# A change to a kernel

A Trainium2 kernel in raw Bass. Each change is traced through the code before it is run; then its result is given, and at the end why.

## The inputs

From the reference program:

~~~python
kernel_name = 'mk_decoder_postln_d1_seqx_r4_0fdf3f'
~~~

The reference program's inputs, by name, type and shape:

~~~text
x: float32 [8, 512, 256]
ctx_512: float32 [8, 1024, 128]
L0_attn_W_qkv: float32 [256, 3072]
L0_attn_RF: float32 [16, 64, 64]
L0_attn_W_out: float32 [1024, 256]
L0_attn_b_out: float32 [256]
L0_xattn_Wk: float32 [256, 256]
L0_xattn_bk: float32 [256]
L0_xattn_Wq: float32 [256, 256]
L0_xattn_bq: float32 [256]
L0_xattn_Wv: float32 [256, 256]
L0_xattn_bv: float32 [256]
L0_xattn_Wck: float32 [128, 256]
L0_xattn_bck: float32 [256]
L0_xattn_Wcq: float32 [256, 256]
L0_xattn_bcq: float32 [256]
L0_xattn_Wcv: float32 [128, 256]
L0_xattn_bcv: float32 [256]
L0_xattn_Wp: float32 [256, 256]
L0_xattn_bp: float32 [256]
L0_ffn_gate_w: float32 [8, 256]
L0_ffn_gate_b: float32 [8]
L0_ffn_w1: float32 [8, 1024, 256]
L0_ffn_b1: float32 [8, 1024]
L0_ffn_w2: float32 [8, 256, 1024]
L0_ffn_b2: float32 [8, 256]
~~~

## The kernel

This version passes the check below. Parts that the changes do not touch are left out, as marked.

~~~python
import numpy as np
import concourse.bass as bass
from concourse import mybir
from contextlib import ExitStack
F32 = mybir.dt.float32
F32R = mybir.dt.float32r
BF16 = mybir.dt.bfloat16
I32 = mybir.dt.int32
U32 = mybir.dt.uint32
ALU = mybir.AluOpType
ACT = mybir.ActivationFunctionType
AX = mybir.AxisListType
P = 128
B, T, C = 8, 512, 256
NT = T // P
KC = C // P
LH, LD = 16, 64
LR = LH * LD
NPAIR = LH // 2
QUAD = 32
NQ = P // QUAD
XH, XD = 16, 16
TC_, CC = 1024, 128
NTC = TC_ // P
E, HID = 8, 1024
NHC = HID // P
LN_EPS = 1e-5
STAB = 1e-6
# ... lines 29 to 36 stand in the diff
VW = XD + 1
# ... lines 38 to 48 stand in the diff
    ("kf2", "A", 1, ("qf3",)), ("rank", "D", 0, ("x2T",)), ("kf3", "A", 3, ("kf1",))]
NQF = 4
NJ = len(JOBS)
JN = {name: n for n, (name, _, _, _) in enumerate(JOBS)}
WHO = {name: who for name, who, _, _ in JOBS}
# ... lines 54 to 77 stand in the diff
NU = NSELF + NTC
E_COLS = [512, 512, 256] + [BANK] * NTC
NMU = 2 * NT + len(MAX_SELF)
# ... lines 81 to 103 stand in the diff
        while maxima and (count or maxima[0][0] == "row"):
            count -= maxima[0][0] == "max"
            taken.append(maxima.pop(0))
        return taken
    order = []
    for name, part, count in FIRST_PARTS:
# ... lines 110 to 135 stand in the diff
def reciprocals_later():
    order = [e for e in ORDER if e[0] in ("max", "turn")]
    for p in range(PAIRS - 1):
        at = order.index(("turn", p, 0))
# ... lines 140 to 143 left out
RING = [e for e in ORDER if e[0] in ("max", "row", "turn")]
RING_AT = {e: n for n, e in enumerate(RING)}
NRING, NRED = len(RING), sum(e[0] == "max" for e in RING) + 1
LAST_TURN = ("turn", PAIRS - 1, 0)
RED_AT = {e: sum(f[0] == "max" or f == LAST_TURN for f in RING[:n + 1]) for n, e in enumerate(RING)}
NEXP = PAIRS * NU
TILE = 128
TH = TILE // P
# ... lines 152 to 160 left out
def decoder(nc, x, xT, ctxT, wqkT, wv_l, rf, w_out, b_out, wk, bk, wq, bq, wv, bv, wck, bck, wcq, bcq,
# ... lines 162 to 165 left out
    with ctx:
        ident = ctx.enter_context(nc.sbuf_tensor("ident", [P, P], F32))
# ... lines 168 to 172 left out
        with nc.sbuf_tensor("w2s", [P, E * NHC * C], F32) as w2s, \
                nc.sbuf_tensor("w1s0", [P, KC, HID], F32) as w1s0, nc.sbuf_tensor("w1s1", [P, KC, HID], F32) as w1s1:
            pass
        w1s = [w1s0, w1s1]
        attentions(nc, x, xT, ctxT, wqkT, wv_l, rf, w_out, b_out, wk, bk, wq, bq, wv, bv, wck, bck,
                   wcq, bcq, wcv, bcv, wp, bp, gate_wT, gate_b, w2T, ident_d, mask_qk, mask_kq, sel_d, fold_d,
                   tri_d, iota_d, number_d, ident, eid, w2s, w1s, b1s, w1T, b1p, s_moved, s_w2, s_w, xs, nb)
        experts(nc, ident, eid, w2s, w1s, b1s, s_moved, s_w2, s_w, xs, w1T, b1p, b2, out)
# ... lines 181 to 221 stand in the diff
        rowno = sb("rowno", [P, 1], I32)
        rowin = sb("rowin", [P, 1], I32)
# ... lines 224 to 232 left out
        bias_c = sb("bias_c", [P, 4, KC])
# ... lines 234 to 240 left out
        ctxT_s = sb("ctxT_s", [P, TC_])
        phiq = big_a[:].rearrange("p (j t) -> p j t", j=NPAIR)
# ... lines 243 to 249 stand in the diff
        kvh = sb("kvh", [P, NPAIR, LD])
        ksbd = sb("ksbd", [P, NPAIR * QUAD + 4])
# ... lines 252 to 254 left out
        mv = sb("mv", [P, 4, NT])
# ... lines 256 to 268 stand in the diff
        y_s = sb("y_s", [P, NT, C])
# ... lines 270 to 289 left out
        prior = sb("prior", [P, E + 1, E])
        first = sb("first", [P, E + 1])
# ... lines 292 to 301 left out
        ps = [ctx.enter_context(nc.psum_tensor(f"ps{i}", [P, 2 * BANK], F32)) for i in range(4)]
        eslot = [ps[2], ps[3]]
        mbank = [ps[0][:, 0:BANK], ps[0][:, BANK:2 * BANK], ps[1][:, 0:BANK]]
# ... lines 305 to 313 left out
        s_wprod = sem("s_wprod")
# ... lines 315 to 321 stand in the diff
        s_act = sem("s_act")
        s_dve = sem("s_dve")
# ... lines 324 to 337 stand in the diff
        s_av = sem("s_av")
# ... lines 339 to 347 left out
        s_pace = sem("s_pace")
        s_held = sem("s_held")
# ... lines 350 to 355 left out
        def cur(b, per, k):
            return b * per + (per + k)
# ... lines 358 to 366 left out
        def _(sp):
# ... lines 368 to 375 stand in the diff
            rf_v = rf.rearrange("(j a) d r -> a d j r", a=2)
# ... lines 377 to 394 left out
            for s in range(2):
                for a in range(2):
                    for a2 in range(2):
                        half = SWAP[s] ^ a2
# ... lines 399 to 413 left out
            for q in range(NQ):
                for dup in range(2):
                    for half in range(2):
                        row, head = q * QUAD + 4 * dup + 2 * half, 2 * (half * NQ + q)
                        sp.dma_start(sel_f[row:row + 2], sel_d[head:head + 2]).then_inc(s_sel, 16)
# ... lines 419 to 512 stand in the diff
                sp.dma_start(w2s[:, e * NHC * C:(e + 1) * NHC * C].rearrange("p (k c) -> p k c", k=NHC),
                             w2T[e].rearrange("(k p) c -> p k c", p=P)).then_inc(s_w2, 16)
            sp.wait_ge(s_dve, N_DVE * (nb + 1))
# ... lines 516 to 520 left out
        @block.gpsimd
# ... lines 522 to 527 stand in the diff
            pool.wait_ge(s_setup, 4)
            xs_rows = xs.rearrange("t r c -> (t r) c")
            def first_sum():
                nc.gpsimd.tensor_tensor(psum01, phik[:, 0, :], phik[:, 1, :], ALU.add).then_inc(s_psum, 1)
# ... lines 532 to 534 left out
            with pool.Fori(0, nb) as b:
                pool.wait_ge(s_x, (b + 1) * 32)
                pool.wait_ge(s_dve, cur(b, N_DVE, DVE_AT["proj1"] - N_DVE))
# ... lines 538 to 540 left out
                pool.wait_ge(s_tile, cur(b, NJ, JN["attn1"] + 1))
                pool.sem_inc(s_past, 1)
                nc.gpsimd.memset(vca[:, :, :, XD:VW], 1.0).then_inc(s_vone, 1)
                pool.wait_ge(s_ln, cur(b, 2, 1))
# ... lines 545 to 555 stand in the diff
                    pool.sem_inc(s_past, 1)
                    for j, col in EXP_SELF[n]:
                        block = es[:, k % ERING, :].rearrange("p (a c) -> p a c", a=HB)[:, :, col:col + P]
# ... lines 559 to 561 left out
                def results(p):
# ... lines 563 to 568 left out
                    rows = sums_of()
# ... lines 570 to 587 left out
        def _(pe):
            mm, tr = nc.tensor.matmul, nc.tensor.transpose
# ... lines 590 to 617 left out
            def job(b, name, fill, act=None, dve=None, hold=False):
                fill(ready(b, name, act, dve, hold)).then_inc(s_tile, 1)
            def part(b, name, n, fill):
                last = fill(ready(b, name) if n == 0 else ps[SLOT[name]], (n,))
                if n == PARTS[name] - 1:
                    last.then_inc(s_tile, 1)
            def ring_slot(b, entry):
                n = RING_AT[entry]
# ... lines 626 to 632 stand in the diff
                        pe.wait_ge(s_red, cur(b, NRED, RED_AT[former]))
                return mbank[n % MBANKS]
            def max_unit(b, p, m):
# ... lines 636 to 650 stand in the diff
                        last = mm(pb[:, col:col + w], hq[i][at, t * P:(t + 1) * P], hk[i][at, 0:w], start=True, stop=True)
                else:
                    t, half = divmod(n, 2)
                    last = mm(pb, hq[i][at, T + t * P:T + (t + 1) * P],
                              hk[i][at, T + half * BANK:T + (half + 1) * BANK], start=True, stop=True)
                last.then_inc(s_ring, 1)
# ... lines 657 to 688 stand in the diff
                    pe.wait_ge(s_vone, b + 1)
# ... lines 690 to 692 left out
                if own:
                    pe.wait_ge(s_cut, cur(b, PAIRS * NSELF, p * NSELF + n + 1))
# ... lines 695 to 697 left out
                for j, col in (EXP_SELF[n] if own else [(n - NSELF, 0)]):
                    first = j if own else 0
                    for f in range(2):
# ... lines 701 to 703 left out
                        for a in range(HB):
# ... lines 705 to 708 left out
                            row = (f * HB + a) * ZW
# ... lines 710 to 712 left out
            def turn_results(b, p):
                pb = ring_slot(b, ("turn", p, 0))
                pe.wait_ge(s_keep, cur(b, PAIRS, p + 1))
                for w in range(2):
                    for c in range(2):
                        col = (w * 2 + c) * P
# ... lines 719 to 752 left out
            with pe.Fori(0, nb) as b:
# ... lines 754 to 878 left out
                def rows(src, w, tiles=range(NT)):
# ... lines 880 to 936 left out
                def rank(t):
# ... lines 938 to 941 left out
                    for i in range(NT):
                        last = mm(t[:, NT * E:(NT + 1) * E], ones[:], onehot[:, i], start=i == 0, stop=i == NT - 1)
                    return last
                job(b, "rank", rank, dve="gate")
# ... lines 946 to 952 stand in the diff
            def relu_q(i, t):
# ... lines 954 to 960 left out
            act.sem_inc(s_act, N_ACT)
            with act.Fori(0, nb) as b:
                def full(name):
                    act.wait_ge(s_tile, cur(b, NJ, JN[name] + 1))
                    if name in HALF:
                        return ps[SLOT[name]][:, HALF[name] * BANK:(HALF[name] + 1) * BANK]
# ... lines 967 to 984 stand in the diff
                                     ACT.Copy).then_inc(s_act, 1)
                for k in range(2):
                    t = full(f"m{k}")
                    nc.scalar.activation(m_s[:, 4 * k:4 * k + 4, :], t[:].rearrange("p (a c) -> p a c", a=4),
                                         ACT.Copy).then_inc(s_act, 1)
                for k in range(2):
# ... lines 991 to 1018 stand in the diff
                    act.wait_ge(s_av, cur(b, NEXP, k + 1 - ERING))
                    nc.scalar.activation(es[:, k % ERING, :].rearrange("p (a c) -> p a c", a=HB)[:, :, 0:w],
                                         eslot[k % 2][:].rearrange("p (a c) -> p a c", a=HB)[:, :, 0:w],
                                         ACT.Exp, scale=SCALE).then_inc(s_exp, 1)
                def keep(p):
                    act.wait_ge(s_av, cur(b, NEXP, (p + 1) * NU))
# ... lines 1025 to 1033 left out
                for kind, p, n in ORDER:
# ... lines 1035 to 1039 left out
                        exp_unit(p, n)
                    elif kind == "keep":
# ... lines 1042 to 1062 stand in the diff
                nc.scalar.activation(x1T[:], t[:].rearrange("p (c t) -> p c t", c=KC), ACT.Copy).then_inc(s_act, 1)
                for i in range(2, NT):
                    relu_k(i, full(f"kf{i}")).then_inc(s_act, 1)
        @block.vector
        def _(dve):
            v = nc.vector
            steps = [0]
# ... lines 1070 to 1072 left out
            dve.sem_inc(s_max, PAIRS)
            dve.sem_inc(s_ys, PAIRS)
# ... lines 1075 to 1081 stand in the diff
            v.memset(ones[:], 1.0)
# ... lines 1083 to 1102 left out
            v.tensor_copy(upto[:, 0:B * NT], iota[:])
            v.tensor_scalar(upto[:, B * NT:NTILE], iota[:, 0:NTILE - B * NT], float(B * NT), None, ALU.add)
# ... lines 1105 to 1119 stand in the diff
            v.tensor_tensor(bp_bc[:], ps[0][:, 0:C], bp_bc[:], ALU.add).then_inc(s_fold, 1)
            dve.wait_ge(s_fold, 2)
            dve.sem_inc(s_dve, N_DVE)
            def other_sums(psums):
                v.tensor_tensor(psum23, phik[:, 2, :], phik[:, 3, :], ALU.add).then_inc(s_psum, 1)
                dve.wait_ge(s_psum, psums)
                v.tensor_tensor(psum01, psum01, psum23, ALU.add).then_inc(s_psum, 1)
            dve.wait_ge(s_relu, 2 * NQF)
            other_sums(2)
            with dve.Fori(0, nb) as b:
# ... lines 1130 to 1133 left out
                def full(name):
                    dve.wait_ge(s_tile, cur(b, NJ, JN[name] + 1))
                    if name in HALF:
                        return ps[SLOT[name]][:, HALF[name] * BANK:(HALF[name] + 1) * BANK]
                    return ps[SLOT[name]]
                t = full("ksum")
                kcols = ksbd[:, 0:2 * (P + 2)].rearrange("p (h w) -> p h w", h=2)
                for a in range(2):
                    for dup in range(2):
                        col, part = 4 * dup + a, slice(a * LD, (a + 1) * LD)
                        last = v.tensor_copy(kcols[part, :, col:col + (NQ - 1) * QUAD + 1:QUAD],
                                             t[part, 0:NPAIR].rearrange("p (h c) -> p h c", h=2))
                last.then_inc(s_dve, 1)
                t = full("norm")
                step(v.tensor_scalar(den[:], t[:, 0:T], STAB, None, ALU.add))
# ... lines 1149 to 1166 stand in the diff
                def residual(name, half, apart=C):
                    t = full(name)
                    i = slice(2 * half, 2 * half + 2)
                    v.tensor_tensor(r_s[:, i, :], t[:, 0:2 * apart].rearrange("p (i c) -> p i c", i=2)[:, :, 0:C], xb[:, i, :],
                                    ALU.add).then_inc(s_dve, 1)
                    dve.wait_ge(s_dve, cur(b, N_DVE, DVE_AT[name]))
# ... lines 1173 to 1179 left out
                residual("attn1", 1, BANK)
                dve.wait_ge(s_sent, b + 1)
# ... lines 1182 to 1195 stand in the diff
                        dve.sem_inc(s_held, 1)
# ... lines 1197 to 1214 stand in the diff
                def last_results():
# ... lines 1216 to 1218 left out
                    dve.wait_ge(s_ring, cur(b, NRING, s + 1))
# ... lines 1220 to 1224 left out
                    rows = sums_of()
# ... lines 1226 to 1285 left out
def layer_norm_steps(v, step, src, dst, stats, mv, nwt, nwi, done, n=NT):
# ... lines 1287 to 1304 left out
        last = v.tensor_scalar(dst[:, i, :], src[:, i, :], mv[:, 0, i:i + 1], y0[:, i:i + 1],
                               ALU.subtract, ALU.mult)
# ... lines 1307 to 1312 left out
def experts(nc, ident, eid, w2s, w1s, b1s, s_moved, s_w2, s_w, xs, w1T, b1p, b2, out):
    ctx = ExitStack()
    with ctx:
        def sb(name, shape, dt=F32):
            return ctx.enter_context(nc.sbuf_tensor(name, shape, dt))
        def sem(name):
            return ctx.enter_context(nc.semaphore(name))
# ... lines 1320 to 1335 left out
        py = [ctx.enter_context(nc.psum_tensor(f"py{i}", [P, TH, 512], F32)) for i in range(2)]
        s_pace = sem("e_pace")
# ... lines 1338 to 1355 left out
        def _(sp):
# ... lines 1357 to 1376 left out
        def _(pool):
# ... lines 1378 to 1400 left out
            ROWS = TH * 16
# ... lines 1402 to 1415 left out
        def _(pe):
            mm, tr = nc.tensor.matmul, nc.tensor.transpose
# ... lines 1418 to 1456 left out
        def _(act):
# ... lines 1458 to 1478 left out
        def _(dve):
            v = nc.vector
            steps = [0]
# ... lines 1482 to 1505 left out
def kernel(**inputs):
# ... lines 1507 to 1522 left out
    at = np.arange(P)
# ... lines 1524 to 1538 left out
    for name in _ORDER:
        arrays[f"in_{name}"] = c(a[name])
        args.append(nc.dram_tensor(f"in_{name}", a[name].shape, mybir.dt.from_np(a[name].dtype), kind="ExternalInput").ap())
    args.append(nc.dram_tensor("out_0", (B, T, C), F32, kind="ExternalOutput").ap())
# ... lines 1543 to 1545 left out
~~~

## The check

Each version is built for the chip and then run in the instruction-level simulator with its race detector on. The run must end, and the outputs must be finite and agree with the reference within bounds. A version can fail by a data race, a semaphore race, a deadlock, NaN or inf, wrong values, a read of memory that it has not written, or a refusal by the build. The simulator fills memory that was never written with NaN and refuses most reads of bytes that still belong to an earlier tile.

## Change 1, to the kernel above

~~~diff
--- before.py
+++ after.py
@@ -29,8 +29,9 @@
 SCALE = float(1.0 / np.sqrt(XD))
 NEG = -1e30
 LOWEST = -3.0e38
-HROW = 4 * XD
-MROW = HROW // NT
+ROWS = 2 * XD
+MAXROW = 1
+MCOLS = 2 * 2 * NT
 ZW = 32
 HG = 2
 HP = P // HG
@@ -38,11 +39,11 @@
 RW = XD + 1
 JOBS = [
     ("g0", "A", 0, ("rank",)), ("ksum", "D", 1, ("kf2",)), ("norm", "D", 2, ("gate",)), ("g1", "A", 3, ("kf3",)),
-    ("bc0", "D", 0, ("g0",)), ("bc1", "D", 1, ("ksum",)), ("kc0", "B", 2, ("norm",)), ("kv", "A", 3, ("g1",)),
+    ("bc0", "D", 0, ("g0",)), ("bc1", "D", 1, ("ksum",)), ("kc0", "A", 2, ("norm",)), ("kv", "A", 3, ("g1",)),
     ("bc2", "D", 0, ("bc0",)), ("bc3", "D", 1, ("bc1",)), ("m0", "A", 2, ("kc0",)), ("m1", "A", 3, ("kv",)),
     ("attn0", "D", 0, ("bc2",)), ("attn1", "D", 1, ("bc3",)), ("vc0", "A", 2, ("m0",)), ("vc1", "A", 3, ("m1",)),
-    ("kc1", "B", 0, ("attn0",)), ("x1a", "A", 1, ("attn1",)), ("x1b", "D", 1, ("attn1",)), ("qc0", "B", 2, ("vc0",)), ("q0", "B", 3, ("vc1",)),
-    ("k0", "B", 0, ("kc1",)), ("v", "A", 2, ("qc0",)), ("qc1", "A", 3, ("q0",)), ("q1", "A", 3, ("q0",)),
+    ("kc1", "A", 0, ("attn0",)), ("x1a", "A", 1, ("attn1",)), ("x1b", "D", 1, ("attn1",)), ("qc0", "D", 2, ("vc0",)), ("q0", "A", 3, ("vc1",)),
+    ("k0", "D", 0, ("kc1",)), ("v", "A", 2, ("qc0",)), ("qc1", "A", 3, ("q0",)), ("q1", "A", 3, ("q0",)),
     ("k1", "A", 2, ("v",)), ("qf0", "A", 3, ("qc1", "q1")), ("qf1", "A", 2, ("k1",)),
     ("qf2", "A", 2, ()), ("yT", "A", 3, ()), ("proj0", "D", 0, ()), ("proj1", "D", 0, ()), ("qf3", "A", 1, ()),
     ("kf0", "A", 2, ("qf2",)), ("kf1", "A", 3, ("yT",)), ("x2T", "A", 0, ("proj0", "proj1")), ("gate", "D", 2, ("kf0",)),
@@ -54,24 +55,18 @@
 SLOT = {name: slot for name, _, slot, _ in JOBS}
 FORMER = {name: former for name, _, _, former in JOBS}
 HALF = {"x1a": 0, "x1b": 1, "qc1": 0, "q1": 1, "proj0": 0, "proj1": 1}
-ACT_AT = {name: sum(who in "AB" for _, who, _, _ in JOBS[:n + 1]) for name, n in JN.items()}
-DVE_AT = {name: sum(who in "DB" for _, who, _, _ in JOBS[:n + 1]) for name, n in JN.items()}
+ACT_AT = {name: sum(who == "A" for _, who, _, _ in JOBS[:n + 1]) for name, n in JN.items()}
+DVE_AT = {name: sum(who == "D" for _, who, _, _ in JOBS[:n + 1]) for name, n in JN.items()}
 N_ACT, N_DVE = ACT_AT["kf3"], DVE_AT["kf3"]
-STAGED = {"kc0": (0, 0, ("qc1", "q1")), "kc1": (1, 0, ("q0", "k1")), "qc0": (0, 0, ("kc0",)), "q0": (1, 0, ("kc1",)),
-          "k0": (0, T, ("kc0",)), "qc1": (0, 0, ("qc0",)), "q1": (0, T, ("k0",)), "k1": (1, T, ("kc1",))}
-POOL_LOW = ("qc1", "q1", "k1")
-LAST_STAGED = ("q0", "qc1", "q1", "k1")
-ST = {n: 16 * (2 if n[0] == "q" else 1) for n in STAGED}
+STAGED = ("kc0", "kc1", "qc0", "q0", "k0", "qc1", "q1", "k1")
 HB = 2
 PAIRS = XH // HB
-SLOTS = 5
-EARLY = 2
+SLOTS = 4
+LEAD = SLOTS - 1
 BANK = 512
-NEARC, NEAR = 4 * 16, 8 * 16
-CROSS_AT = {p: sum(16 if q == 0 else 32 for q in range(p % SLOTS, p + 1, SLOTS)) for p in range(PAIRS)}
-SELF_AT = {p: sum(0 if q == 0 else 32 for q in range(p % SLOTS, p + 1, SLOTS)) for p in range(PAIRS)}
-CROSS = [max(CROSS_AT[p] for p in range(i, PAIRS, SLOTS)) for i in range(SLOTS)]
-SELF = [max(SELF_AT[p] for p in range(i, PAIRS, SLOTS)) for i in range(SLOTS)]
+LOAD = 2 * 16
+LANDED = {p: 2 * LOAD * (p // SLOTS + 1) for p in range(PAIRS)}
+EACH = 2 * LOAD * (PAIRS // SLOTS)
 MAX_SELF = [[(3, 0)], [(2, 0), (0, 384)], [(1, 0)]]
 EXP_SELF = [[(0, 0)], [(1, 0), (3, 384)], [(2, 0)]]
 NSELF = len(EXP_SELF)
@@ -81,23 +76,24 @@
 MBANKS = 3
 MAXES = NMU * HB
 ERING = 4
-AHEAD = 6
+AHEAD = 10
 ROW_AFTER = 4
-BEHIND = 4
+FIRST_ROW = 2
+BEHIND = 3
 LATER = 2
 SWAP = (0, 1)
 def head_half(j, a):
     half = a ^ SWAP[j % 4 // 2]
     return slice(half * LD, (half + 1) * LD)
 FIRST_PARTS = [("v", 1, 3), ("qc1", 0, 3), ("q1", 0, 3), ("k1", 0, 3),
-               ("qf0", 0, 4), ("qf0", 1, 4), ("qf1", 0, 4), ("qf1", 1, 4)]
+               ("qf0", 0, 4), ("qf0", 1, 4), ("qf1", 0, 4), ("qf1", 1, 3)]
 PARTS = {"v": 2, "qf0": 2, "qf1": 2, "qf2": 2, "qf3": 2, "kf2": 2}
 def heads_order():
     maxima = []
     for p in range(PAIRS):
         maxima += [("max", p, m) for m in range(MAXES)]
     for p in range(PAIRS):
-        at = maxima.index(("max", p, MAXES - 1)) + 1 + (ROW_AFTER if p + 1 < PAIRS else 0)
+        at = maxima.index(("max", p, MAXES - 1)) + 1 + (FIRST_ROW if p == 0 else ROW_AFTER if p + 1 < PAIRS else 0)
         maxima.insert(at, ("row", p, 0))
     def take(count):
         taken = []
@@ -110,26 +106,25 @@
         order += take(count)
         order.append(("part", name, part))
     order += take(MAXES + AHEAD - sum(count for _, _, count in FIRST_PARTS))
-    turns, late = [], []
+    turns, held = [], []
     steps = PAIRS * NU
-    for k in range(0, steps + BEHIND, 2):
+    for k in range(steps + BEHIND):
+        if k < steps:
+            order.append(("exp", *divmod(k, NU)))
         order += take(HB)
-        weighed = late + [m for m in (k - BEHIND, k - BEHIND + 1) if m >= 0]
-        late = []
-        if turns:
-            order.append(turns.pop())
-        for m in weighed:
-            if m % NU == 0 and m and order[-1] == ("keep", m // NU - 1, 0):
-                late.append(m)
-                continue
+        kept = order[-1][0] == "keep" or order[-1 - HB][0] == "keep" or order[-1 - HB - 1][0] == "keep"
+        if k >= BEHIND:
+            held.append(k - BEHIND)
+        if held and held[0] % NU == 0 and held[0] and kept and k + 1 < steps + BEHIND:
+            continue
+        for m in held:
             order.append(("weigh", *divmod(m, NU)))
+            if m % NU == 0 and turns:
+                order.append(turns.pop())
             if m % NU == NU - 1:
                 order.append(("keep", m // NU, 0))
                 turns.append(("turn", m // NU, 0))
-        order += take(HB)
-        order += [("exp", *divmod(m, NU)) for m in (k, k + 1) if m < steps]
-        order += [("weigh", *divmod(m, NU)) for m in late]
-        late = []
+        held = []
     assert not maxima
     return order + [("part", "qf2", 0)] + turns + [("part", "qf2", 1)]
 ORDER = heads_order()
@@ -181,41 +176,34 @@
 def attentions(nc, x, xT, ctxT, wqkT, wv_l, rf, w_out, b_out, wk, bk, wq, bq, wv, bv, wck, bck,
                wcq, bcq, wcv, bcv, wp, bp, gate_wT, gate_b, w2T, ident_d, mask_qk, mask_kq, sel_d, fold_d,
                tri_d, iota_d, number_d, ident, eid, w2s, w1s, b1s, w1T, b1p, s_moved, s_w2, s_w, xs, nb):
-    scr_k = {name: nc.dram_tensor(f"scr_{name}", [PAIRS, HB, XD, 2, w], F32, kind="Internal").ap()
-             for name, w in (("k", T), ("kc", TC_))}
-    scr_q = {name: nc.dram_tensor(f"scr_{name}", [PAIRS, HB, XD, 2, 2, T], F32, kind="Internal").ap()
-             for name in ("q", "qc")}
     ctx = ExitStack()
     with ctx:
         def sb(name, shape, dt=F32):
             return ctx.enter_context(nc.sbuf_tensor(name, shape, dt))
         def sem(name):
             return ctx.enter_context(nc.semaphore(name))
-        hk = [sb(f"hk{i}", [P, T + TC_], F32R) for i in range(SLOTS - 1)]
-        hq = [sb(f"hq{i}", [P, 2 * T], F32R) for i in range(SLOTS - 1)]
+        hk = [sb(f"hk{i}", [P, T + TC_]) for i in range(SLOTS)]
+        hq = [sb(f"hq{i}", [P, 2 * T]) for i in range(SLOTS)]
         va = sb("va", [P, NT, XH, VW])
-        mrow = [sb(f"mrow{i}", [P, T], F32R) for i in range(2)]
-        mpad = sb("mpad", [P, P])
+        mrow = [sb(f"mrow{i}", [MCOLS, P]) for i in range(2)]
+        mpad = [sb(f"mpad{i}", [P, MCOLS]) for i in range(2)]
         zt = sb("zt", [P, 2 * NT * HB, VW])
-        sb("spare", [P, (NT - 1) * P - 2 * NT * HB * VW])
         wq_s = sb("wq_s", [P, KC, C])
         wk_s = sb("wk_s", [P, KC, C])
         wcq_s = sb("wcq_s", [P, KC, C])
         wv_s = sb("wv_s", [P, KC, C])
         with nc.sbuf_tensor("den", [P, T], F32) as den, nc.sbuf_tensor("rhi", [P, T], F32R) as rhi, \
-                nc.sbuf_tensor("rT", [P, T], F32R) as rT:
+                nc.sbuf_tensor("rT", [P, T], F32R) as rT, nc.sbuf_tensor("ahead_c", [P, 912], F32), \
+                nc.sbuf_tensor("big_c", [P, 4 * LR], F32) as big_c:
             pass
-        with nc.sbuf_tensor("whole", [P, len(POOL_LOW), T], F32) as whole:
-            pass
-        hk.append(sb("hk4", [P, T + TC_], F32R))
-        with nc.sbuf_tensor("big_c", [P, 4 * LR], F32) as big_c:
-            pass
+        es = sb("es", [P, ERING, HB * BANK])
         vca = sb("vca", [P, NTC, XH, VW])
-        es = sb("es", [P, ERING, HB * BANK])
+        sb("behind_c", [P, 160])
         big_a = sb("big_a", [P, NPAIR * T])
         with nc.sbuf_tensor("big_b", [P, NT * LR], F32) as big_b:
             pass
-        staged = sb("staged", [P, 2, 2, 2 * T], F32R)
+        stage = {"kc": sb("stage_kc", [P, KC, TC_]), "qc": sb("stage_qc", [P, KC, T]),
+                 "q": sb("stage_q", [P, KC, T]), "k": sb("stage_k", [P, KC, T])}
         causal = sb("causal", [P, NT * P], BF16)
         sel = sb("sel", [P, NPAIR, P], F32R)
         lowrow = sb("lowrow", [P, 1])
@@ -243,7 +231,6 @@
         phik = big_b[:].rearrange("p (i r) -> p i r", i=NT)
         rfbd = big_a[:, 0:NPAIR * P].rearrange("p (j r) -> p j r", j=NPAIR)
         wqkT_s = big_b[:].rearrange("p (j c) -> p j c", j=2 * NPAIR)
-        stage = staged[:]
         g_s = big_c[:, 0:KC * LR].rearrange("p (k r) -> p k r", k=KC)
         m_s = big_c[:, KC * LR:KC * LR + NPAIR * C].rearrange("p (j c) -> p j c", j=NPAIR)
         sel_f = big_c[:, 0:NPAIR * P].rearrange("p (j r) -> p j r", j=NPAIR)
@@ -256,13 +243,8 @@
         nwt = sb("nwt", [P, 5, NT])
         nwi = sb("nwi", [P, 2, NT], I32)
         x1 = sb("x1", [P, NT, CR])
-        with nc.sbuf_tensor("x1T", [P, KC, T], F32) as x1T:
-            pass
-        hq.append(sb("hq4", [P, 2 * T], F32R))
-        craw = [sb(f"craw{i}", [P, NT, HB, 3]) for i in range(2)]
-        minus = sb("minus", [P, 2], F32R)
-        minus_f = sb("minus_f", [P, 2])
-        inblock = sb("inblock", [P, NT])
+        x1T = sb("x1T", [P, KC, T])
+        craw = [sb(f"craw{i}", [P, NT, HB, 2]) for i in range(2)]
         zk = sb("zk", [P, 2, T // 2])
         rec = sb("rec", [P, 2 * NT * HB])
         yn = sb("yn", [P, 2 * NT * HB, XD])
@@ -315,7 +297,7 @@
         s_x = sem("s_x")
         s_ctx = sem("s_ctx")
         s_early = sem("s_early")
-        s_low = sem("s_low")
+        s_minus = sem("s_minus")
         s_relu = sem("s_relu")
         s_fold = sem("s_fold")
         s_tile = sem("s_tile")
@@ -324,14 +306,12 @@
         s_dstep = sem("s_dstep")
         s_xb = sem("s_xb")
         s_ln = sem("s_ln")
-        s_st = {n: sem(f"s_st_{n}") for n in STAGED}
         s_cross = [sem(f"s_cross{i}") for i in range(SLOTS)]
         s_self = [sem(f"s_self{i}") for i in range(SLOTS)]
-        s_near = sem("s_near")
-        s_nearc = sem("s_nearc")
         s_ring = sem("s_ring")
         s_red = sem("s_red")
         s_max = sem("s_max")
+        s_turned = sem("s_turned")
         s_mrow = sem("s_mrow")
         s_sc = sem("s_sc")
         s_exp = sem("s_exp")
@@ -368,8 +348,6 @@
             def const(dst, src):
                 sp.dma_start(dst, src).then_inc(s_const, 16)
             sp.sem_inc(s_sent, 1)
-            for n in STAGED:
-                sp.sem_inc(s_st[n], ST[n])
             wqk_v = wqkT.rearrange("(j p) c -> p j c", p=P)
             sp.dma_start(wqkT_s[:, 0:WJ], wqk_v[:, 0:WJ]).then_inc(s_wqk[0], 16)
             sp.wait_ge(s_zrf, 1)
@@ -419,94 +397,67 @@
             sp.wait_ge(s_setup, 2)
             for n in range(NZ):
                 sp.dma_start(xs_flat[:, n * BLANKS * CR:(n + 1) * BLANKS * CR], blank).then_inc(s_blank, 16)
-            def near(name, done):
-                stg, at, _ = STAGED[name]
-                to = (hk if name[0] == "k" else hq)[0]
-                col = T if name[:2] == "qc" else 0
-                for n in range(2):
-                    for dup in range(2):
-                        row = 2 * n + dup if name[0] == "k" else 2 * dup + n
-                        sp.dma_start(to[row:P:4, col:col + T].bitcast(F32), stage[0:HB * XD, stg, n, at:at + T].bitcast(F32)).then_inc(done, 16)
-            def store(b, name, done=None):
-                stg, at, _ = STAGED[name]
-                if WHO[name] == "B":
-                    sp.wait_ge(s_dve, cur(b, N_DVE, DVE_AT[name]))
-                else:
-                    sp.wait_ge(s_low, b * len(POOL_LOW) + (POOL_LOW.index(name) + 1))
-                if done is not None:
+            def staged(b, *names):
+                for name in names:
+                    if WHO[name] == "A":
+                        sp.wait_ge(s_act, cur(b, N_ACT, ACT_AT[name]))
+                    else:
+                        sp.wait_ge(s_dve, cur(b, N_DVE, DVE_AT[name]))
                     sp.sem_inc(s_pace, 1)
-                    near(name, done)
-                half = slice(int(name[-1]) * PAIRS // 2, (int(name[-1]) + 1) * PAIRS // 2)
-                if name[:-1] in scr_k:
-                    to = scr_k[name[:-1]][half]
-                    sp.dma_start(to.rearrange("p a r w t -> (p a r) w t"),
-                                 stage[:, stg, :, at:at + to.shape[-1]].bitcast(F32)).then_inc(s_st[name], 16)
-                else:
-                    to = scr_q[name[:-1]][half]
-                    for w in range(2):
-                        sp.dma_start(to[:, :, :, w].rearrange("p a r d t -> (p a r) d t"),
-                                     stage[:, stg, :, at:at + T].bitcast(F32)).then_inc(s_st[name], 16)
-            def stored(b, names):
-                for n in names:
-                    sp.wait_ge(s_st[n], cur(b, ST[n], ST[n]))
-                    sp.sem_inc(s_pace, 1)
-            def free_slot(b, p):
-                if p >= SLOTS:
-                    sp.wait_ge(s_sc, cur(b, NEXP, (p - SLOTS + 1) * NU))
-                    sp.sem_inc(s_pace, 1)
-                if p == SLOTS - 1:
-                    sp.wait_ge(s_low, (b + 1) * len(POOL_LOW))
-                    sp.sem_inc(s_pace, 1)
-            def load_keys(name, p, at, done):
-                src = scr_k[name][p].rearrange("a r w t -> (a r w) t")
-                rows, cols = src.shape
-                sp.dma_start(hk[p % SLOTS][:, at:at + cols].bitcast(F32),
-                             src.unsqueeze(1).broadcast_to([rows, 2, cols])).then_inc(done, 16)
-            def load_queries(name, p, at, done):
-                sp.dma_start(hq[p % SLOTS][:, at:at + T].bitcast(F32),
-                             scr_q[name][p].rearrange("a r w d t -> (a r w d) t")).then_inc(done, 16)
+            def load(name, p, to, col, done):
+                of, first = stage[name], p % (PAIRS // 2) * HB * XD
+                w = of.shape[-1]
+                for u in range(2):
+                    sp.dma_start(to[p % SLOTS][u * HB * ROWS:(u + 1) * HB * ROWS:2, col:col + w],
+                                 of[first:first + HB * XD, p // (PAIRS // 2), :]).then_inc(done[p % SLOTS], 16)
             def load_cross_keys(p):
-                load_keys("kc", p, T, s_cross[p % SLOTS])
+                load("kc", p, hk, T, s_cross)
             def load_cross_queries(p):
-                load_queries("qc", p, T, s_cross[p % SLOTS])
-            def load_self(p):
-                load_queries("q", p, 0, s_self[p % SLOTS])
-                load_keys("k", p, 0, s_self[p % SLOTS])
+                load("qc", p, hq, T, s_cross)
+            def load_own_queries(p):
+                load("q", p, hq, 0, s_self)
+            def load_own_keys(p):
+                load("k", p, hk, 0, s_self)
+            def place_maxima(b, p):
+                sp.wait_ge(s_turned, cur(b, PAIRS, p + 1))
+                sp.sem_inc(s_pace, 1)
+                for a in range(HB):
+                    at = a * ROWS + MAXROW
+                    sp.dma_start(hq[p % SLOTS][at:at + 1, :].rearrange("p (n c) -> p n c", c=P),
+                                 mrow[p % 2][a * 2 * NT:(a + 1) * 2 * NT, :]).then_inc(s_mrow, 16)
+            sp.wait_ge(s_minus, SLOTS)
             with sp.Fori(0, nb) as b:
                 following = sp.snap((b + 1) % nb)
-                store(b, "kc0")
                 sp.wait_ge(s_xb, cur(b, 2, 1))
                 sp.sem_inc(s_pace, 1)
                 sp.wait_ge(s_tile, cur(b, NJ, JN["g1"] + 1))
                 sp.sem_inc(s_pace, 1)
                 load_x(following)
-                stored(b, ("kc0",))
-                for p in range(PAIRS // 2):
+                staged(b, "kc0")
+                for p in range(SLOTS):
                     load_cross_keys(p)
-                store(b, "kc1")
-                for n, done in (("qc0", s_nearc), ("q0", s_near), ("k0", s_near)):
-                    store(b, n, done)
-                sp.sem_inc(s_pace, 1)
-                stored(b, ("qc0",))
-                for p in range(1, EARLY):
+                staged(b, "qc0")
+                load_cross_queries(0)
+                staged(b, "q0")
+                load_own_queries(0)
+                staged(b, "k0")
+                load_own_keys(0)
+                for p in range(1, SLOTS):
                     load_cross_queries(p)
-                stored(b, ("q0", "k0"))
-                for p in range(1, EARLY):
-                    load_self(p)
-                sp.wait_ge(s_tile, cur(b, NJ, JN["kc1"] + 1))
-                sp.sem_inc(s_pace, 1)
+                    load_own_queries(p)
+                    load_own_keys(p)
                 load_context(following)
-                for n in ("qc1", "q1", "k1"):
-                    store(b, n)
-                sp.sem_inc(s_pace, 1)
-                for p in range(EARLY, PAIRS):
-                    if p == PAIRS // 2:
-                        stored(b, ("kc1", "qc1", "q1", "k1"))
-                    if p >= PAIRS // 2:
-                        free_slot(b, p)
-                        load_cross_keys(p)
-                    load_cross_queries(p)
-                    load_self(p)
+                for p in range(PAIRS):
+                    place_maxima(b, p)
+                    if 1 <= p < PAIRS - LEAD:
+                        if p == 1:
+                            staged(b, "kc1", "qc1", "q1", "k1")
+                        sp.wait_ge(s_sc, cur(b, NEXP, p * NU))
+                        sp.sem_inc(s_pace, 1)
+                        load_cross_keys(p + LEAD)
+                        load_cross_queries(p + LEAD)
+                        load_own_queries(p + LEAD)
+                        load_own_keys(p + LEAD)
             sp.wait_ge(s_av, NEXP * (nb + 1))
             sp.wait_ge(s_ys, PAIRS * (nb + 1))
             for e in range(E):
@@ -522,6 +473,9 @@
         def _(pool):
             pool.sem_inc(s_xb, 2)
             pool.sem_inc(s_cut, PAIRS * NSELF)
+            for i in range(SLOTS):
+                nc.gpsimd.memset(hk[i][:], -1.0)
+                nc.gpsimd.memset(hq[i][:], 0.0).then_inc(s_minus, 1)
             nc.gpsimd.iota(rowno[:], [[0, 1]], base=0, channel_multiplier=1).then_inc(s_rows, 1)
             pool.wait_ge(s_rows, 1)
             pool.wait_ge(s_const, 16 * LOADS)
@@ -545,11 +499,6 @@
                 for i in range(NT):
                     last = nc.gpsimd.tensor_tensor(xb[:, i, :], x1[:, i, 0:C], bp_bc[:], ALU.add)
                 last.then_inc(s_xb, 1)
-                for n, name in enumerate(POOL_LOW):
-                    stg, at, _ = STAGED[name]
-                    pool.wait_ge(s_act, cur(b, N_ACT, ACT_AT[name]))
-                    nc.gpsimd.tensor_tensor(stage[:, stg, 1, at:at + T], whole[:, n, :],
-                                            stage[:, stg, 0, at:at + T].bitcast(F32), ALU.subtract).then_inc(s_low, 1)
                 def cut(p, n):
                     k = p * NU + n
                     pool.wait_ge(s_exp, cur(b, NEXP, k + 1))
@@ -626,7 +575,7 @@
                 if n >= MBANKS:
                     kind, p, _ = former = RING[n - MBANKS]
                     if kind == "row":
-                        pe.wait_ge(s_mrow, cur(b, PAIRS, p + 1))
+                        pe.wait_ge(s_turned, cur(b, PAIRS, p + 1))
                     elif kind == "turn" and former != LAST_TURN:
                         pe.wait_ge(s_zt, cur(b, PAIRS - 1, p + 1))
                     else:
@@ -636,15 +585,11 @@
                 n, a = divmod(m, HB)
                 i = p % SLOTS
                 if (n, a) == (0, 0):
-                    if p == 0:
-                        pe.wait_ge(s_nearc, (b + 1) * NEARC)
-                    pe.wait_ge(s_cross[i], b * CROSS[i] + CROSS_AT[p])
+                    pe.wait_ge(s_cross[i], b * EACH + LANDED[p])
                 if (n, a) == (2 * NT, 0):
-                    if p == 0:
-                        pe.wait_ge(s_near, (b + 1) * NEAR)
-                    else:
-                        pe.wait_ge(s_self[i], b * SELF[i] + SELF_AT[p])
-                pb, at = ring_slot(b, ("max", p, m)), slice(a * HROW, (a + 1) * HROW)
+                    pe.wait_ge(s_self[i], b * EACH + LANDED[p])
+                pb, first = ring_slot(b, ("max", p, m)), (HB + a) * ROWS
+                at = slice(first, first + ROWS)
                 if n >= 2 * NT:
                     for t, col in MAX_SELF[n - 2 * NT]:
                         w = (t + 1) * P
@@ -657,32 +602,21 @@
             def maxima_rows(b, p):
                 pb = ring_slot(b, ("row", p, 0))
                 pe.wait_ge(s_max, cur(b, PAIRS, p + 1))
-                tr(pb[:, 0:P], mpad[:], ident[:]).then_inc(s_ring, 1)
+                tr(pb[0:MCOLS, 0:P], mpad[p % 2][:], ident[:]).then_inc(s_ring, 1)
             def exp_scores(b, p, n):
                 i, k = p % SLOTS, p * NU + n
                 if n == 0:
-                    pe.wait_ge(s_mrow, cur(b, PAIRS, p + 1))
+                    pe.wait_ge(s_mrow, (b * PAIRS + p + 1) * HB * 16)
                 if k == 0:
                     pe.wait_ge(s_act, cur(b, N_ACT, ACT_AT["qf1"]))
                 pe.wait_ge(s_exp, cur(b, NEXP, k - 1))
                 pb = [eslot[k % 2][:, a * BANK:(a + 1) * BANK] for a in range(HB)]
-                rows = [slice(a * HROW, (a + 1) * HROW) for a in range(HB)]
-                w = int(n >= NSELF)
-                neg = [minus[at, w:w + 1].broadcast_to([HROW, P]) for at in rows]
-                if n < NSELF:
-                    for j, col in EXP_SELF[n]:
-                        w = T - j * P
-                        for a, at in enumerate(rows):
-                            mm(pb[a][:, col:col + w], hk[i][at, j * P:(j + 1) * P], hq[i][at, j * P:T],
-                               start=True, stop=False)
-                        for a, at in enumerate(rows):
-                            last = mm(pb[a][:, col:col + w], neg[a], mrow[p % 2][at, j * P:T], start=False, stop=True)
-                else:
-                    j = n - NSELF
-                    for a, at in enumerate(rows):
-                        mm(pb[a], hk[i][at, T + j * P:T + (j + 1) * P], hq[i][at, T:2 * T], start=True, stop=False)
-                    for a, at in enumerate(rows):
-                        last = mm(pb[a], neg[a], mrow[p % 2][at, :], start=False, stop=True)
+                rows = [slice(a * ROWS, (a + 1) * ROWS) for a in range(HB)]
+                for j, col in (EXP_SELF[n] if n < NSELF else [(n - NSELF, 0)]):
+                    key, query, w = (j * P, j * P, T - j * P) if n < NSELF else (T + j * P, T, T)
+                    for a in range(HB):
+                        last = mm(pb[a][:, col:col + w], hk[i][rows[a], key:key + P], hq[i][rows[a], query:query + w],
+                                  start=True, stop=True)
                 last.then_inc(s_sc, 1)
             def weigh(b, p, n):
                 if p == 0 and n == 0:
@@ -946,7 +880,7 @@
                 job(b, "kf3", kfeat(3))
         @block.scalar
         def _(act):
-            act.sem_inc(s_mrow, PAIRS)
+            act.sem_inc(s_turned, PAIRS)
             act.sem_inc(s_exp, NEXP)
             act.sem_inc(s_keep, PAIRS)
             act.sem_inc(s_zt, PAIRS - 1)
@@ -967,18 +901,14 @@
                     return ps[SLOT[name]]
                 t = full("g0")
                 nc.scalar.activation(g_s[:, 0, :], t[:], ACT.Copy).then_inc(s_act, 1)
-                def high_part(name, bias_n, m, w, last=True):
-                    stg, at, before = STAGED[name]
-                    t = full(name)
-                    for n in before:
-                        act.wait_ge(s_st[n], cur(b, ST[n], 0 if n in LAST_STAGED else ST[n]))
-                    high = nc.scalar.activation(stage[:, stg, 0, at:at + w], t[:, 0:w], ACT.Identity,
-                                                bias=bias_c[:, bias_n, m:m + 1])
-                    if last:
-                        high.then_inc(s_act, 1)
+                def stage_part(name, bias_n):
+                    m = int(name[-1])
+                    of = stage[name[:-1]]
+                    nc.scalar.activation(of[:, m, :], full(name)[:, 0:of.shape[-1]], ACT.Identity,
+                                         bias=bias_c[:, bias_n, m:m + 1]).then_inc(s_act, 1)
                 t = full("g1")
                 nc.scalar.activation(g_s[:, 1, :], t[:], ACT.Copy).then_inc(s_act, 1)
-                high_part("kc0", 1, 0, TC_)
+                stage_part("kc0", 1)
                 t = full("kv")
                 act.wait_ge(s_setup, 4)
                 nc.scalar.activation(kvh[:], t[:, 0:NPAIR * LD].rearrange("p (j r) -> p j r", j=NPAIR),
@@ -991,28 +921,16 @@
                     t = full(f"vc{k}")
                     nc.scalar.activation(vca[:, 4 * k:4 * k + 4, :, 0:XD], t[:].rearrange("p (a h d) -> p a h d", a=4, h=XH),
                                          ACT.Copy).then_inc(s_act, 1)
-                high_part("kc1", 1, 1, TC_)
+                stage_part("kc1", 1)
                 nc.scalar.activation(x1T[:, 0, :], full("x1a"), ACT.Copy).then_inc(s_act, 1)
-                high_part("qc0", 3, 0, T)
-                high_part("q0", 2, 0, T)
-                high_part("k0", 0, 0, T)
-                def whole_part(name, bias_n):
-                    t = full(name)
-                    high_part(name, bias_n, 1, T, last=False)
-                    nc.scalar.activation(whole[:, POOL_LOW.index(name), :], t[:, 0:T], ACT.Identity,
-                                         bias=bias_c[:, bias_n, 1:2]).then_inc(s_act, 1)
+                stage_part("q0", 2)
                 def values():
                     nc.scalar.activation(va[:, :, :, 0:XD], full("v")[:].rearrange("p (i h d) -> p i h d", i=NT, h=XH),
                                          ACT.Copy).then_inc(s_act, 1)
                 def maxima_rows(p):
                     n = RING_AT["row", p, 0]
                     act.wait_ge(s_ring, cur(b, NRING, n + 1))
-                    if p >= 2:
-                        act.wait_ge(s_sc, cur(b, NEXP, (p - 1) * NU))
-                    for t in range(NT):
-                        last = nc.scalar.activation(mrow[p % 2][:, t * P:(t + 1) * P], mbank[n % MBANKS][:, 0:P],
-                                                    ACT.Copy, scale=inblock[:, t:t + 1])
-                    last.then_inc(s_mrow, 1)
+                    nc.scalar.activation(mrow[p % 2][:], mbank[n % MBANKS][0:MCOLS, 0:P], ACT.Copy).then_inc(s_turned, 1)
                 def exp_unit(p, n):
                     w, k = E_COLS[n], p * NU + n
                     act.wait_ge(s_sc, cur(b, NEXP, k + 1))
@@ -1042,21 +960,13 @@
                         keep(p)
                     elif p == "v":
                         values()
-                    elif p == "qc1":
-                        act.wait_ge(s_nearc, (b + 1) * NEARC)
-                        whole_part("qc1", 3)
-                    elif p == "q1":
-                        act.wait_ge(s_near, (b + 1) * NEAR)
-                        whole_part("q1", 2)
-                    elif p == "k1":
-                        whole_part("k1", 0)
+                    elif p in ("qc1", "q1", "k1"):
+                        stage_part(p, {"qc1": 3, "q1": 2, "k1": 0}[p])
                     elif kind == "part" and n == 1:
                         relu_q(int(p[-1]), full(p)).then_inc(s_act, 1)
                 t = full("yT")
                 nc.scalar.activation(yT_s, t[:].rearrange("p (c t) -> p c t", c=KC), ACT.Copy).then_inc(s_act, 1)
                 relu_q(3, full("qf3")).then_inc(s_act, 1)
-                for n in LAST_STAGED:
-                    act.wait_ge(s_st[n], cur(b, ST[n], ST[n]))
                 for i in range(2):
                     relu_k(i, full(f"kf{i}")).then_inc(s_act, 1)
                 t = full("x2T")
@@ -1075,7 +985,6 @@
             v.memset(rfbd, 0.0).then_inc(s_zrf, 1)
             v.memset(sel_f, 0.0).then_inc(s_zsel, 1)
             v.memset(blank, 0.0)
-            v.memset(mpad[:], 0.0)
             v.memset(ksbd[:], 0.0)
             v.memset(onescol[:], 1.0)
             v.memset(va[:], 1.0)
@@ -1105,15 +1014,12 @@
             v.tensor_scalar(full_at[:], iota[:, 0:MORE], float(TILE), None, ALU.mult)
             v.tensor_tensor(below[:], iota[:, 0:E + 1].unsqueeze(2).broadcast_to([P, E + 1, E]),
                             iota[:, 0:E].unsqueeze(1).broadcast_to([P, E + 1, E]), ALU.is_gt)
-            v.reduce_sum(minus_f[:], ident[:].rearrange("p (b c) -> p c b", c=MROW)[:, 0:2, :], AX.X)
-            v.reduce_sum(inblock[:], ident[:].rearrange("p (a t c) -> p t a c", a=HB, t=NT), AX.XY)
             v.tensor_tensor(bv_c[:, 0, :], bv_c[:, 0, :], bv_c[:, 1, :], ALU.add).then_inc(s_fold, 1)
             dve.wait_ge(s_sel, 16 * SEL_DMA)
             v.tensor_copy(sel[:], sel_f).then_inc(s_setup, 1)
             dve.wait_ge(s_rows, 1)
             v.tensor_scalar(rowin[:], rowno[:], QUAD - 1, None, ALU.bitwise_and).then_inc(s_rows, 1)
             dve.wait_ge(s_rows, 2)
-            v.tensor_scalar(minus[:], minus_f[:], -1.0, None, ALU.mult)
             v.tensor_scalar(lowrow[:], rowin[:], 4.0, -1.0, ALU.is_ge, ALU.mult).then_inc(s_rows, 1)
             dve.wait_ge(s_rows, 3)
             dve.wait_ge(s_early, 2 * NQF + 1)
@@ -1149,18 +1055,11 @@
                 step(v.reciprocal(den[:], den[:]))
                 step(v.tensor_copy(rhi[:], den[:]))
                 v.scalar_tensor_tensor(rT[:], rhi[:].bitcast(F32), lowrow[:, 0:1], den[:], ALU.mult, ALU.add).then_inc(s_dve, 1)
-                def low_part(name, bias_n, m, w):
-                    stg, at, _ = STAGED[name]
-                    t = full(name)
-                    dve.wait_ge(s_act, cur(b, N_ACT, ACT_AT[name]))
-                    for c in range(0, w, 512):
-                        last = v.scalar_tensor_tensor(stage[:, stg, 1, at + c:at + c + 512], t[:, c:c + 512],
-                                                      bias_c[:, bias_n, m:m + 1],
-                                                      stage[:, stg, 0, at + c:at + c + 512].bitcast(F32), ALU.add, ALU.subtract)
-                    last.then_inc(s_dve, 1)
+                def stage_part(name, bias_n):
+                    m = int(name[-1])
+                    v.tensor_scalar(stage[name[:-1]][:, m, :], full(name)[:, 0:T], bias_c[:, bias_n, m:m + 1], None,
+                                    ALU.add).then_inc(s_dve, 1)
                 for k in range(4):
-                    if k == 2:
-                        low_part("kc0", 1, 0, TC_)
                     t = full(f"bc{k}")
                     v.tensor_tensor(phiq[:, 2 * k:2 * k + 2, :], phiq[:, 2 * k:2 * k + 2, :],
                                     t[:].rearrange("p (a t) -> p a t", a=2), ALU.mult).then_inc(s_dve, 1)
@@ -1182,14 +1081,19 @@
                 dve.wait_ge(s_blank, 16 * NZ)
                 v.tensor_copy(x1[:, :, C], number[:, bass.ds(b * NT, NT)])
                 layer_norm()
-                low_part("kc1", 1, 1, TC_)
                 v.tensor_copy(x1T[:, 1, :], full("x1b")).then_inc(s_dve, 1)
-                low_part("qc0", 3, 0, T)
-                low_part("q0", 2, 0, T)
-                low_part("k0", 0, 0, T)
+                stage_part("qc0", 3)
+                stage_part("k0", 0)
+                def columns(p):
+                    return mpad[p % 2][:].rearrange("p (a w t) -> p a w t", a=HB, w=2)
+                def own_col(p, a, t):
+                    return columns(p)[:, a, 0, t:t + 1]
                 def reduce(p, m):
                     s = RING_AT["max", p, m]
                     n, a = divmod(m, HB)
+                    if (n, a) == (2 * NT, 0) and p >= 2:
+                        dve.wait_ge(s_ring, cur(b, NRING, RING_AT["row", p - 2, 0] + 1))
+                        dve.sem_inc(s_held, 1)
                     dve.wait_ge(s_ring, cur(b, NRING, s + 1))
                     pb = mbank[s % MBANKS]
                     if n >= 2 * NT:
@@ -1197,18 +1101,15 @@
                         for t, col in MAX_SELF[n - 2 * NT]:
                             own = pb[:, col:col + (t + 1) * P]
                             last = v.tensor_tensor_reduce(own, own, causal[:, (NT - 1 - t) * P:NT * P], 1.0, LOWEST,
-                                                          ALU.add, ALU.max, craw[p % 2][:, t, a:a + 1, 0])
+                                                          ALU.add, ALU.max, own_col(p, a, t))
                     else:
                         t, half = divmod(n, 2)
-                        last = v.reduce_max(craw[p % 2][:, t, a:a + 1, 1 + half], pb, AX.X)
+                        last = v.reduce_max(craw[p % 2][:, t, a:a + 1, half], pb, AX.X)
                     last.then_inc(s_red, 1)
                     if m == MAXES - 1:
                         dve.wait_ge(s_red, cur(b, NRED, RED_AT["max", p, m]))
-                        if p:
-                            dve.wait_ge(s_ring, cur(b, NRING, RING_AT["row", p - 1, 0] + 1))
-                        rows = mpad[:].rearrange("p (a t c) -> p t a c", a=HB, t=NT)
-                        v.tensor_tensor(rows[:, :, :, 0:2], craw[p % 2][:, :, :, 0:2], craw[p % 2][:, :, :, 0:3:2],
-                                        ALU.max).then_inc(s_max, 1)
+                        v.tensor_tensor(columns(p)[:, :, 1, :].rearrange("p a t -> p t a"), craw[p % 2][:, :, :, 0],
+                                        craw[p % 2][:, :, :, 1], ALU.max).then_inc(s_max, 1)
                 def reciprocals(p):
                     dve.wait_ge(s_zt, cur(b, PAIRS - 1, p + 1))
                     v.reciprocal(rec[:], zt[:, :, XD]).then_inc(s_rec, 1)
~~~

### Trace

1. The hunks in order.
- Constants: `ROWS = 32`, `MAXROW = 1`, `MCOLS = 16`.
- JOBS: the "B" drains become "A" or "D". `ACT_AT` and `DVE_AT` follow.
- `STAGED`, `SLOTS = 4`, `LEAD = 3`, `LOAD`, `LANDED` and `EACH` replace the old counters.
- Order constants (`AHEAD = 10`, `FIRST_ROW`, `BEHIND = 3`) and the order loop change.
- SBUF layout: DRAM scratch goes, `hk`/`hq` become four fp32 slots, `mrow`/`mpad` shrink, `spare` goes, `ahead_c` and `behind_c` appear, `big_c` and `es` move, and `stage` becomes four tensors. `x1T` stands alone and `craw` shrinks.
- Semaphores: `s_low`, `s_st`, `s_near` and `s_nearc` go; `s_minus` and `s_turned` come.
- SP: direct SBUF loads and `place_maxima`.
- Pool: fills of `hk`/`hq`; the low parts go.
- PE: 32-row matmuls and waits on `s_turned`/`s_mrow`.
- ACT: `stage_part`, and a maxima copy into `mrow`.
- DVE: `stage_part`; `own_col` maxima written to `mpad`.

2. Arithmetic of the scores. `load` writes rows `u*64:(u+1)*64:2`, 32 even rows per copy, from 32 channels of `stage`. Odd rows keep -1.0 in `hk` and 0.0 in `hq`. The maxima use blocks at 64 and 96, where odd rows add 0. The exps use blocks at 0 and 32, where rows 1 and 33 hold the maxima, so -1 times the max is added. Every read odd row is written: Pool memsets the slots and SP waits on `s_minus` at 4 before any load. The arithmetic stands.

3. Counts of `s_cross` and `s_self`. Each gets four DMAs per pair, 64. `LANDED[0]` = 64, `LANDED[4]` = 128, `EACH` = 128. Pair 4 loads into slot 0 after `sp.wait_ge(s_sc, cur(b, NEXP, p * NU))` with p = 1, which is pair 0's last exp; PE waited for pair 0's landing before that. Pair 7 is loaded at p = 4, after pair 3's exps. The increments cannot mix.

4. Can the increments of two pairs meet in `s_mrow`? Each pair adds 32 and PE waits for `(b*8+p+1)*32`. `place_maxima(p+1)` needs `s_turned` for row p+1. With `NMU` = 11 and `MAXES` = 22, 32 maxima precede exp 0. Row 1 follows maximum 48, taken at k = 7, so after exp (0,0), which waited for pair 0's 32. Row p+1 comes near k = 11p+7, and the last row earlier still but after exp (6,0). Row 0 of the next batch follows exp (7,0). One pair is in flight at a time. Closed by `if n == 0: pe.wait_ge(s_mrow, ...)`.

5. Reuse of `mrow[p % 2]`. ACT rewrites it for p+2 after row p+2 rings, which follows exp (p,0) on PE, which waited for the DMA that read it. `mpad[p % 2]` own columns are guarded by the wait on row p-2's ring. `stage` rewrites in the next batch follow PE's waits on every landing. These hold.

6. SBUF layout, where the scoped tensors are freed and the following ones reuse their bytes. Count bytes per partition from the point X where `den` starts, which is also where `es` starts.
- Freed group: `den` 2048, `rhi` 2048, `rT` 2048, `ahead_c` 912*4 = 3648, so `big_c` starts at X+9792. It has 4*1024*4 = 16384 bytes and ends at X+26176.
- Real group: `es` 4*1024*4 = 16384, `vca` 8*16*17*4 = 8704, ending at X+25088. `behind_c` 160*4 = 640 ends at X+25728. `big_a` starts there.
So does `big_c` share 26176 - 25728 = 448 bytes with `big_a`, that is 112 fp32 columns?

7. Padding could close that gap, so the absolute position is summed too. `w2s` takes 65536 bytes, `w1s0` and `w1s1` 8192 each. From the same base: `hk` 24576, `hq` 16384, `va` 4352, `mrow` 1024, `mpad` 128, `zt` 1088, four weights 8192, giving X = 55744. Then `big_c` starts at 65536 and ends at 81920, exactly `w1s0` plus `w1s1`, which agrees with unpadded sums. `big_a` starts at 81472. The overlap is 448 bytes. In the old layout `vca` plus `es`, 25088, covered all 16384 bytes of `big_c`.

8. Are those bytes used on both sides? `g_s` takes columns 0 to 2047 of `big_c`, and `m_s` takes `KC * LR` to `KC * LR + NPAIR * C`, 2048 to 4095. The last 112 columns are `m_s[:, 7, 144:256]`. The first 112 columns of `big_a` are `phiq[:, 0, 0:112]`. Both are live together: DVE scales `phiq` in `bc0`..`bc3`, ACT writes `m_s` in `m0` and `m1`, and the `attn` jobs follow both. The fill of `attn` is in a left-out line, but normalised `phiq` has no other purpose after the `bc` scaling.

9. Order of the overlapping accesses. `bc0` writes `phiq[:, 0:2, :]`. PE fills `bc2` in slot 0 only after `bc0` is drained, and `m1` is later in JOBS. ACT waits for `m1`'s `s_tile`, then writes `m_s[:, 4:8, :]`. So the clobber is ordered after the scaling, and no race is needed. `attn0` comes after, and takes entries of m in place of the query features of tokens 0 to 111 in the first head pair. The bytes are written and finite, and both tensors are allocated.

10. Remaining places. The DMA in `place_maxima` pairs [1, 8, 128] with [8, 128], equal element counts; the Trainium skill does not say whether the builder minds. PSUM `pb[0:16, 0:128]` is read by ACT in fp32, legal. Transposing `mpad` of 16 columns gives 16 partitions, matching `MCOLS`. DVE reads at most one PSUM tensor per op in `stage_part`.

11. Weighing. The counters, slots and maxima rows hold up. The fault met on every schedule is the 448-byte overlap: `m1` overwrites 112 columns of `phiq` before the linear attention uses them. The forecast is wrong values, with a data race as the lesser possibility if a left-out access to those bytes is unordered.

Verdict before the run: it gives wrong values (chance of passing: 8 in 100).

### Result

The version failed with a data race.

~~~text
RaceCondition: Single-core race (core 0)
READ(big_a) without proper synchronization with prior op WRITE(big_c) which is Activation instruction #14, but this READ is only synchronized with Activation instructions through #13.
Prior Instruction I-3030 : ACT Activation wait:S[s_tile]>=R[Activation_tmp_3027] out=[dt.float32@big_c_set+3072:[[4096, 128], [1, 1024]]] in=[dt.float32@ps3_set:[[1024, 128], [1, 1024]], 0, 1, 0] func=ActivationFunctionType.Copy  update:S[s_act]++1
Current Instruction I-866 :  PE Matmult wait:S[s_dve]>=R[PE_tmp_863] out=[dt.float32@ps0_set:[[1024, 128], [1, 256]]] in=[dt.float32@big_c_set+2048:[[4096, 128], [1, 256]], dt.float32@big_a_set:[[4096, 128], [1, 128]]] start_tensor_calc=True stop_tensor_calc=False tile_size=(128, 128) tile_position=(0, 0) 
~~~

## Trying a fix

Steps 6 to 9 found this overlap. Activation #14 writes `big_c` from element 3072, the `m1` half; its last 112 columns are `big_a`'s first, which the PE matmult reads synchronized only through #13. `behind_c` needs 272 columns; shortening `ahead_c` would leave `w1s1` over `big_a`.

~~~diff
--- before.py
+++ after.py
@@ -199,5 +199,5 @@
         es = sb("es", [P, ERING, HB * BANK])
         vca = sb("vca", [P, NTC, XH, VW])
-        sb("behind_c", [P, 160])
+        sb("behind_c", [P, 272])
         big_a = sb("big_a", [P, NPAIR * T])
         with nc.sbuf_tensor("big_b", [P, NT * LR], F32) as big_b:
~~~

With 272 columns `behind_c` takes 1088 bytes, so `big_a` starts at 81920, exactly where `big_c` and `w1s1` end, and `m1` no longer touches `phiq`. All later tensors move up 448 bytes. The printed tensors changed here still total about 4960 bytes less than before the change, so space should suffice. What remains is a fault that the early race hid, in the maxima copies, the new order or a left-out line; the traced counters make that less likely. Chance of passing: 88 in 100.

The patched version passed the check.

The run confirms that 272 columns in `behind_c` clear the check and that the 448 extra bytes fit; it does not test the other hunks one by one, and the patched version was not run on a chip. The patch cures the fault, adds no wait and gives up no part of the change, only those bytes. That `w1s1` over `big_a` would do harm stays unproven, since the weight loads are left out; the printed sizes do give that overlap.

## Why change 1 failed

A write through one tensor and an access through another that share bytes need a wait between them when they run on different engines; the message applies this rule. A wait alone does not save the data: if it puts the write first, the read still takes the wrong bytes, so tensors that are live together need bytes of their own. Before the change `vca` and `es` covered all of `big_c`. The Trainium skill's page "Trainium Architecture — The Big Picture" calls unsynced concurrent access to the same memory a real hazard: on a chip, a `phiq` read after the ACT write would take entries of `m_s`.

The trace in hindsight. Steps 6 to 8 found the overlap with the right bytes and columns, but step 8 also said that "the `attn` jobs follow both", which is false for the ACT write of `m1`: the message shows an `attn0` read that does not wait for it. Step 9 rightly placed the write of `m1` after the DVE scaling in `bc0`, but then said "`attn0` comes after", taking the order in JOBS as an order between ACT and PE. It concluded "no race is needed" without asking which wait holds the PE read behind the ACT write.

The printed entry `("attn0", "D", 0, ("bc2",))` shows that the slot's former job is `bc2`, a DVE job, so refilling slot 0 does not by itself wait for the drain of `m1`. The first product of head pair 0 needs only the half of `m_s` that `m0` fills; the half that `m1` writes starts at pair 4. Step 11 then called the overwrite a fault "met on every schedule", which is false because the read may also come before the write, and it ranked the race second. On a chip wrong values are possible as well, but no run shows them.

To carry over. When a change to scoped SBUF tensors makes two live tensors share bytes, list every reader and writer of the shared columns on each engine and find the wait, explicit drain or barrier that orders each pair that includes a write. Program or job order across engines is no order.
